# A change to a kernel

A Trainium2 kernel in raw Bass. Each change is traced through the code before it is run; then its result is given, and at the end why.

## The inputs

The reference program's inputs, by name, type and shape:

~~~text
L0_attn_x: float32 [2, 2048, 128]
L0_attn_Wq: float32 [128, 128]
L0_attn_Wk: float32 [128, 128]
L0_attn_Wv: float32 [128, 128]
L0_attn_Wo: float32 [128, 128]
L0_attn_delta: float32 [128]
L0_attn_G1: float32 [128, 64]
L0_attn_G2: float32 [64, 128]
L0_attn_norm_w: float32 [128]
L0_ffn_wqkv: float32 [2, 128, 1536]
L0_ffn_q_scale: float32 [2, 64]
L0_ffn_k_scale: float32 [2, 64]
L0_ffn_wo: float32 [2, 512, 128]
L0_ffn_ln_g: float32 [2, 128]
L0_ffn_ln_b: float32 [2, 128]
L0_ffn_w1: float32 [2, 128, 682]
L0_ffn_b1: float32 [2, 682]
L0_ffn_w2: float32 [2, 341, 128]
L0_ffn_b2: float32 [2, 128]
L0_c: float32 [2, 128]
L0_wmod: float32 [128, 768]
L1_attn_W_A: float32 [16, 128]
L1_attn_W_V: float32 [128, 128]
L1_attn_W_O: float32 [128, 128]
L1_attn_b_O: float32 [128]
L1_ffn_gate_w: float32 [16, 128]
L1_ffn_expert_w: float32 [16, 128, 128]
L1_ffn_expert_b: float32 [16, 128]
L1_c: float32 [2, 128]
L1_wmod: float32 [128, 768]
~~~

## The kernel

This version passes the check below. Parts that the changes do not touch are left out, as marked.

~~~python
from contextlib import ExitStack
import concourse.bass as bass
import numpy as np
from concourse import mybir
F32 = mybir.dt.float32
BF16 = mybir.dt.bfloat16
U32 = mybir.dt.uint32
ALU = mybir.AluOpType
ACT = mybir.ActivationFunctionType
AX_X = mybir.AxisListType.X
P = 128
B, T, E = 2, 2048, 128
NT = T // P
TILES = B * NT
# ... lines 15 to 23 left out
DEPTH, WH, WD, WIN = 2, 8, 64, 64
INNER = WH * WD
# ... lines 26 to 29 left out
CH, CD = 16, 8
# ... lines 31 to 33 left out
        self.sem, self.names, self.n = sem, names, 0
# ... lines 35 to 39 left out
    def at(self, name, i):
        if isinstance(i, int):
            i = min(i, TILES - 1)
        return (i + self.base + PRIMED) * len(self.names) + self.names.index(name) + 1
# ... lines 44 to 46 left out
def pipeline(eng, stages, n=TILES):
    lag = max(k for _, k in stages)
    start = -(-lag // RING) * RING
    for s in range(start):
        for f, k in stages:
            if 0 <= s - k:
                f(s - k, (s - k) % RING)
    with eng.Fori(0, (n - start) // RING) as j:
        for u in range(RING):
            for f, k in stages:
                f(j * RING + (start + u - k), (start + u - k) % RING)
    for s in range(n, n + lag):
        for f, k in stages:
            if s - k < n:
                f(s - k, (s - k) % RING)
# ... lines 62 to 67 left out
class Core:
# ... lines 69 to 79 left out
    def sb(self, ctx):
        return lambda name, shape, dt=F32: ctx.enter_context(self.nc.sbuf_tensor(name, shape, dt))
    def steps(self, ctx, name, *names):
        return Steps(ctx.enter_context(self.nc.semaphore(name)), *names)
    def sem(self, ctx, name):
        return ctx.enter_context(self.nc.semaphore(name))
SA, CA, GA, SB, CB, GB = range(6)
def setup(c):
    nc, inp = c.nc, c.inp
    with ExitStack() as ctx:
# ... lines 90 to 102 left out
        with nc.Block() as block:
# ... lines 104 to 113 left out
            def _(act):
                act.wait_ge(loaded, 16 * (LOADS + 1))
                nc.scalar.activation(ex[:, :], cT[:, :], ACT.Exp, scale=-1.0).then_inc(act_done, 1)
            @block.vector
            def _(dve):
# ... lines 119 to 128 left out
                for r in range(4):
                    dve.wait_ge(pe_done, r + 1)
                    for h, (lo, hi) in enumerate(((0, 512), (512, 768))):
                        nc.vector.tensor_copy(flat[:, r, lo:hi], c.bank[2 * r + h][:, 0:hi - lo]).then_inc(vec, 1)
# ... lines 133 to 160 left out
        st = sb(f"{tag}_st", [P, TILES, 6])
# ... lines 162 to 192 left out
def modulate(c, eng, st, rows, i, block, shift, scale):
    b = i // NT
    eng.tensor_tensor(rows, rows, c.mod[:, block, b, scale, :], ALU.mult).then_inc(st("scaled"), 1)
    eng.wait_ge(st.sem, st.at("scaled", i))
    eng.tensor_tensor(rows, rows, c.mod[:, block, b, shift, :], ALU.add).then_inc(st("shifted"), 1)
def linear_attention(c):
# ... lines 199 to 202 left out
    with ExitStack() as ctx:
# ... lines 204 to 221 left out
        last = ring("last", 1)
# ... lines 223 to 229 left out
        og, osq, oT = ring("og", E), ring("osq", E), ring("oT", E)
        ms, rr = ring("ms", GH), ring("rr", GH)
        loaded, pre = c.sem(ctx, "la_loaded"), c.sem(ctx, "la_pre")
        st = lambda name, *names: c.steps(ctx, "la_" + name, *names)
        v_norm = st("v_norm", "norm", "scaled", "shifted")
        p_h, a_h = st("p_h", "hT"), st("a_h", "hT")
# ... lines 236 to 239 left out
        v_kq = st("v_kq", "cum", "last", "k", "q")
# ... lines 241 to 255 left out
        p_oT, a_oT = st("p_oT", "oT"), st("a_oT", "oT")
        p_wo, v_x = st("p_wo", "wo"), st("v_x", "x")
        every = [v_norm, p_h, a_h, p_proj, a_proj, v_clip, a_sig, v_kq, g_dist, v_abs, a_dec, v_qk, g_qk, p_att,
                 v_att, a_kend, a_gate, p_out, v_state, a_sq, v_ms, g_rr, v_on, p_oT, a_oT, p_wo, v_x]
# ... lines 260 to 284 left out
        with nc.Block() as block:
            @block.vector
            def _(dve):
# ... lines 288 to 296 left out
                def keys(i, u):
# ... lines 298 to 301 left out
                    nc.vector.tensor_scalar(last[:, u, :], cum[:, u, P - 1:P], -1.0, None, ALU.mult)\
                      .then_inc(v_kq("last"), 1)
# ... lines 304 to 329 left out
                def update(i, u):
                    dve.wait_ge(p_out.sem, p_out.at("state", i))
                    for h in range(GH):
                        s = slice(GD * h, GD * h + GD)
# ... lines 334 to 351 left out
                def residual(i, u):
# ... lines 353 to 355 left out
                pipeline(dve, [(keys, 2), (update, 4), (normed, 5), (absolute, 2), (levels, 3), (clip, 1),
                               (scaled, 2), (mean_square, 4), (norm, 0), (residual, 5)])
            @block.gpsimd
            def _(gp):
                def distances(i, u):
                    gp.wait_ge(v_kq.sem, v_kq.at("cum", i))
                    for k, h in enumerate(HALVES):
                        blocks = cum[:, u, :].rearrange("p (n w) -> p n w", w=2 * h)
                        nc.gpsimd.tensor_tensor(dist[:, u, k, :].rearrange("p (n w) -> p n w", w=2 * h), blocks,
                                                blocks[:, :, h - 1:h].broadcast_to([P, P // (2 * h), 2 * h]),
# ... lines 366 to 377 left out
                pipeline(gp, [(distances, 2), (ends, 2), (inverse_rms, 4)])
            @block.scalar
            def _(act):
                def kend_rows(i, u):
                    act.wait_ge(p_att.sem, p_att.at("gate", i))
                    nc.scalar.activation(kendT[:, u, :], tr[:, 0:P], ACT.Copy).then_inc(a_kend("kendT"), 1)
                    nc.scalar.activation(eg[:, u, :], tr[:, 2 * P:3 * P], ACT.Exp, scale=-1.0)\
# ... lines 385 to 388 left out
                def o_columns(i, u):
                    act.wait_ge(p_oT.sem, p_oT.at("oT", i))
                    nc.scalar.activation(oT[:, u, :], tr[:, P:2 * P], ACT.Copy).then_inc(a_oT("oT"), 1)
                def decays(i, u):
                    act.wait_ge(v_kq.sem, v_kq.at("last", i))
                    nc.scalar.activation(dstart[:, u, :], cum[:, u, :], ACT.Exp, scale=-1.0,
                                         bias=reset[:, bass.ds(i, 1)]).then_inc(a_dec("start"), 1)
                    nc.scalar.activation(dend[:, u, :], cum[:, u, :], ACT.Exp, bias=last[:, u, :])\
                      .then_inc(a_dec("end"), 1)
                    act.wait_ge(g_dist.sem, g_dist.at("d0", i))
                    nc.scalar.activation(dec[:, u, 0, :], dist[:, u, 0, :], ACT.Exp, scale=-1.0)\
# ... lines 400 to 404 left out
                def projections(i, u):
                    act.wait_ge(p_proj.sem, p_proj.at("g1", i))
                    nc.scalar.activation(ex[:, u, 0, :], proj[:, 0:P], ACT.Exp, bias=delta[:, 0:1], scale=-1.0)\
                      .then_inc(a_proj("exz"), 1)
                    nc.scalar.activation(ex[:, u, 1, :], proj[:, P:2 * P], ACT.Exp, scale=-1.0)\
                      .then_inc(a_proj("exy"), 1)
                    nc.scalar.activation(y[:, u, :], proj[:, P:2 * P], ACT.Copy).then_inc(a_proj("y"), 1)
                    nc.scalar.activation(v[:, u, :], proj[:, 2 * P:3 * P], ACT.Copy).then_inc(a_proj("v"), 1)
                    nc.scalar.activation(g1T[0:GD, u, :], proj[0:GD, 3 * P:4 * P], ACT.Copy)\
                      .then_inc(a_proj("g1"), 1)
                def sigmoids(i, u):
# ... lines 416 to 418 left out
                    nc.scalar.activation(sg[:, u, :, :], ln[:, u, :, :], ACT.Exp, scale=-1.0).then_inc(a_sig("sg"), 1)
                def gate(i, u):
# ... lines 421 to 423 left out
                    nc.scalar.activation(sgate[:, u, :], lg[:, u, :], ACT.Exp, scale=-1.0).then_inc(a_gate("sg"), 1)
                def h_columns(i, u):
                    act.wait_ge(p_h.sem, p_h.at("hT", i))
                    nc.scalar.activation(hT[:, u, :], small[:, 0:P], ACT.Copy).then_inc(a_h("hT"), 1)
                nc.scalar.preload_act_table_set("natural_log_exp_and_others")
                pipeline(act, [(kend_rows, 3), (square, 4), (o_columns, 5), (decays, 2), (projections, 1),
                               (gate, 3), (sigmoids, 1), (h_columns, 0)])
            @block.tensor
            def _(pe):
                def output(i, u):
# ... lines 434 to 437 left out
                    for h in range(GH):
                        m = nc.tensor.matmul(out[:, GD * h:GD * h + GD], attn[:, u, h, :],
                                             v[:, u, GD * h:GD * h + GD], start=False, stop=True,
                                             skip_group_check=True)
# ... lines 442 to 445 left out
                def scores(i, u):
                    pe.wait_ge(v_qk.sem, v_qk.at("ke", i))
                    for k in range(NLEV):
                        pe.wait_ge(v_att.sem, v_att.at("m3" if k < 4 else "m4", i - 1))
                        for h in range(GH):
                            s = slice(GD * h, GD * h + GD)
# ... lines 452 to 457 left out
                    pe.wait_ge(a_oT.sem, a_oT.at("oT", i - 3))
# ... lines 459 to 461 left out
                def o_turn(i, u):
                    pe.wait_ge(a_kend.sem, a_kend.at("eg", i + 2))
                    pe.wait_ge(v_on.sem, v_on.at("on", i))
                    nc.tensor.transpose(tr[:, P:2 * P], og[:, u, :], c.ident[:, :]).then_inc(p_oT("oT"), 1)
                def project(i, u):
                    pe.wait_ge(a_h.sem, a_h.at("hT", i))
# ... lines 468 to 476 left out
                def o_project(i, u):
                    pe.wait_ge(a_oT.sem, a_oT.at("oT", i))
                    pe.wait_ge(a_h.sem, a_h.at("hT", i + 4))
                    nc.tensor.matmul(small[:, 0:P], oT[:, u, :], wog[:, i // NT, :], start=True, stop=True)\
                      .then_inc(p_wo("wo"), 1)
                def h_turn(i, u):
                    pe.wait_ge(v_norm.sem, v_norm.at("shifted", i))
                    pe.wait_ge(v_x.sem, v_x.at("x", i - 5))
                    pe.wait_ge(a_h.sem, a_h.at("hT", i - 1))
                    nc.tensor.transpose(small[:, 0:P], rows[:, u, :], c.ident[:, :]).then_inc(p_h("hT"), 1)
                pipeline(pe, [(output, 4), (scores, 3), (o_turn, 5), (project, 1), (o_project, 5), (h_turn, 0)])
def start_layers(c, y):
    nc = c.nc
    with ExitStack() as ctx:
        v_norm = c.steps(ctx, "sl_norm", "norm", "scaled", "shifted")
        with nc.Block() as block:
            @block.gpsimd
            def _(gp):
                prime(gp, [v_norm])
            @block.vector
            def _(dve):
                dve.wait_ge(v_norm.sem, PRIMED * 3)
                with dve.Fori(0, TILES) as i:
                    normalize(c, v_norm, y[:, i, :], i)
                    dve.wait_ge(v_norm.sem, v_norm.at("norm", i))
                    modulate(c, nc.vector, v_norm, y[:, i, :], i, 0, SB, CB)
def end_layers(c, y):
    nc = c.nc
    with ExitStack() as ctx:
        done = c.sem(ctx, "el_done")
        with nc.Block() as block:
            @block.vector
            def _(dve):
                for b in range(B):
                    t = slice(b * NT, b * NT + NT)
                    nc.vector.tensor_tensor(y[:, t, :], y[:, t, :], rows_bc(c.mod[:, 0, b, GB, :], NT), ALU.mult)\
                      .then_inc(done, 1)
                    dve.wait_ge(done, 2 * b + 1)
                    nc.vector.tensor_tensor(c.x[:, t, :], c.x[:, t, :], y[:, t, :], ALU.add).then_inc(done, 1)
def windowed_attention(c, y, ctx):
    nc, inp, bk = c.nc, c.inp, c.bank
    sb = c.sb(ctx)
    wqkv = sb("wa_wqkv", [P, 3 * INNER])
    wo = sb("wa_wo", [P, INNER // P, E])
    tabs = sb("wa_tabs", [P, 4, NT, WD])
    scales = sb("wa_scales", [P, 4, WD])
    bias32 = sb("wa_bias32", [P, 2, P])
    bias = sb("wa_bias", [P, 2, P], BF16)
    identb = sb("wa_identb", [P, P], BF16)
    keep = sb("wa_keep", [P, TILES + 1])
    ring = lambda name, *shape: sb("wa_" + name, [P, RING, *shape])
    rows, hT = ring("rows", E), ring("hT", P + 1)
    ks = ring("v", INNER)
    vm = ring("vm", INNER)
    pair = lambda name, *shape: sb("wa_" + name, [P, 2, *shape])
    sq = pair("sq", 2, INNER)
    ss, rn, rq = ring("ss", 2 * WH), ring("rn", 2 * WH), ring("rq", WH)
# ... lines 534 to 540 stand in the diff
    ob, oT = pair("o", INNER), pair("oT", INNER // P, P)
    loaded, pre = c.sem(ctx, "wa_loaded"), c.sem(ctx, "wa_pre")
    st = lambda name, *names: c.steps(ctx, "wa_" + name, *names)
    g_stage = st("g_stage", "rows")
    p_h, a_h = st("p_h", "hT"), st("a_h", "lo", "hi", "carry")
    p_qkv = st("p_qkv", "q", "k", "v")
    a_sq = st("a_sq", "q", "k", "v")
    v_rot = st("v_rot", "q1", "q2", "q3", "k1", "k2", "k3")
    v_ss = st("v_ss", "sum", "clip")
# ... lines 550 to 558 stand in the diff
    v_o = st("v_o", "rrs", "o")
    p_oT, a_oT = st("p_oT", "oT"), st("a_oT", "oT")
    p_wo, v_y = st("p_wo", "wo"), st("v_y", "y")
    every = [g_stage, p_h, a_h, p_qkv, a_sq, v_rot, v_ss, g_rot, v_scale, p_turn, a_turn, p_sim, v_max, a_exp,
             p_pT, a_pT, p_pv, v_o, p_oT, a_oT, p_wo, v_y]
    def prepare():
        with nc.Block() as block:
            @block.gpsimd
            def _(gp):
                prime(gp, every)
                nc.gpsimd.memset(kbT[...], 0.0)
                nc.gpsimd.memset(vm[...], 0.0)
                nc.gpsimd.memset(hT[...], 0.0)
            @block.sync
            def _(sp):
                for t, name in ((bias32, "window_bias"), (keep, "batch_keep")):
                    sp.dma_start(t[...], inp[name]).then_inc(loaded, 16)
            @block.vector
            def _(dve):
                nc.vector.tensor_copy(identb[:, :], c.ident[:, :]).then_inc(pre, 1)
                dve.wait_ge(loaded, 32)
                nc.vector.tensor_copy(bias[...], bias32[...]).then_inc(pre, 1)
                dve.wait_ge(pre, 2)
    def load_layer(l):
        n = 10
        with nc.Block() as block:
            @block.sync
            def _(sp):
                li = bass.ds(l, 1)
                sp.dma_start(tabs[...], inp["rotations"]).then_inc(loaded, 16)
                for k, name in enumerate(("L0_ffn_q_scale", "L0_ffn_k_scale")):
                    row = inp[name][li, :]
                    h = WD // 2
                    for dst, lo in ((scales[:, 2 * k, :], 0), (scales[:, 2 * k + 1, 0:h], h),
                                    (scales[:, 2 * k + 1, h:WD], 0)):
                        w = dst.shape[1]
                        sp.dma_start(dst, row[:, lo:lo + w].broadcast_to([P, w])).then_inc(loaded, 16)
                sp.dma_start(wqkv[:, :], inp["L0_ffn_wqkv"][li, :, :].rearrange("a e n -> (a e) n"))\
                  .then_inc(loaded, 16)
                sp.dma_start(wo[...], inp["L0_ffn_wo"][li, :, :].rearrange("a (c p) e -> p (a c) e", p=P))\
                  .then_inc(loaded, 16)
            @block.vector
            def _(dve):
                dve.wait_ge(loaded, l * (16 * 9) + 16 * 11)
                for k in range(4):
                    nc.vector.tensor_tensor(tabs[:, k, :, :], tabs[:, k, :, :], rows_bc(scales[:, k, :], NT),
                                            ALU.mult).then_inc(pre, 1)
                dve.wait_ge(pre, 4 * l + 6)
                dve.nop(nofuse=True)
    def run(l):
        for s in every:
            s.base = l * TILES
        q_bank, k_bank, v_bank, hw_bank, turn_bank, even, odd, o_bank = bk
        heads = lambda ap: ap.rearrange("p (h d) -> p h d", d=WD)
        with nc.Block() as block:
            @block.gpsimd
            def _(gp):
                def stage(i, u):
                    gp.wait_ge(g_rot.sem, g_rot.at("vhi", i - 4))
                    gp.nop(nofuse=True)
                    nc.gpsimd.tensor_copy(rows[:, u, :], y[:, i, :]).then_inc(g_stage("rows"), 1)
                def rotate(i, u):
                    gp.wait_ge(g_rot.sem, g_rot.at("vhi", i - 1))
                    gp.wait_ge(v_rot.sem, v_rot.at("q3", i))
                    nc.gpsimd.tensor_tensor(qr[:, u, :], qr[:, u, :], tmp[:, u % 2, 0, :], ALU.add)\
                      .then_inc(g_rot("q"), 1)
                    gp.wait_ge(v_ss.sem, v_ss.at("clip", i))
                    nc.gpsimd.tensor_tensor(rn[:, u, :], ss[:, u, :], c.minus_half[:, 0:2 * WH], ALU.pow)\
                      .then_inc(g_rot("pow"), 1)
                    gp.wait_ge(v_rot.sem, v_rot.at("k3", i))
                    nc.gpsimd.tensor_tensor(kr[:, u, :], kr[:, u, :], tmp[:, u % 2, 1, :], ALU.add)\
                      .then_inc(g_rot("k"), 1)
                    gp.wait_ge(a_sq.sem, a_sq.at("v", i))
                    gp.wait_ge(g_rot.sem, g_rot.at("k", i))
                    gp.nop(nofuse=True)
                    nc.gpsimd.tensor_copy(vm[0:WIN, u, :], ks[0:WIN, u, :]).then_inc(g_rot("vlo"), 1)
                    gp.wait_ge(g_rot.sem, g_rot.at("vlo", i))
                    gp.wait_ge(p_pv.sem, p_pv.at("o", i - 3))
                    gp.nop(nofuse=True)
                    nc.gpsimd.tensor_copy(vm[WIN:P, (u + 1) % RING, :], ks[WIN:P, u, :]).then_inc(g_rot("vhi"), 1)
                pipeline(gp, [(stage, 0), (rotate, 3)])
            @block.vector
            def _(dve):
                def rotate(i, u):
                    for k, (name, bank, dst) in enumerate((("q", q_bank, qr), ("k", k_bank, kr))):
                        src, out, cross = heads(bank), heads(dst[:, u, :]), heads(tmp[:, u % 2, k, :])
                        cos, sin = tabs[:, 2 * k, i % NT, :], tabs[:, 2 * k + 1, i % NT, :]
                        h = WD // 2
                        dve.wait_ge(a_sq.sem, a_sq.at(name, i))
                        nc.vector.tensor_tensor(out, src, rows_bc(cos, WH), ALU.mult).then_inc(v_rot(name + "1"), 1)
                        nc.vector.tensor_tensor(cross[:, :, 0:h], src[:, :, h:WD], rows_bc(sin[:, 0:h], WH),
                                                ALU.mult).then_inc(v_rot(name + "2"), 1)
                        nc.vector.tensor_tensor(cross[:, :, h:WD], src[:, :, 0:h], rows_bc(sin[:, h:WD], WH),
                                                ALU.mult).then_inc(v_rot(name + "3"), 1)
                def norms(i, u):
                    nc.vector.tensor_reduce(ss[:, u, :], sq[:, u % 2, :, :].rearrange("p a (h d) -> p (a h) d", d=WD),
                                            AX_X, ALU.add).then_inc(v_ss("sum"), 1)
                    dve.wait_ge(v_ss.sem, v_ss.at("sum", i))
                    nc.vector.tensor_scalar_max(ss[:, u, :], ss[:, u, :], 1e-24).then_inc(v_ss("clip"), 1)
                def scale(i, u):
                    dve.wait_ge(g_rot.sem, g_rot.at("pow", i))
                    nc.vector.tensor_scalar(rq[:, u, :], rn[:, u, 0:WH], QK_SCALE, None, ALU.mult)\
                      .then_inc(v_scale("rq"), 1)
                    dve.wait_ge(g_rot.sem, g_rot.at("k", i))
                    kh = heads(kr[:, u, :])
                    nc.vector.tensor_tensor(kh, kh, cols_bc(rn[:, u, WH:2 * WH], WD), ALU.mult)\
# ... lines 665 to 676 stand in the diff
                                                       op1=ALU.mult).then_inc(v_max(f"nb{r}"), 1)
                def output(i, u):
                    dve.wait_ge(a_exp.sem, a_exp.at(f"e{WH - 1}", i))
                    nc.vector.reciprocal(rrs[:, u, :], rs[:, u, :]).then_inc(v_o("rrs"), 1)
                    dve.wait_ge(v_o.sem, v_o.at("rrs", i))
                    dve.wait_ge(p_pv.sem, p_pv.at("o", i))
                    nc.vector.tensor_tensor(heads(ob[:, u % 2, :]), heads(o_bank), cols_bc(rrs[:, u, :], WD), ALU.mult)\
                      .then_inc(v_o("o"), 1)
# ... lines 685 to 691 stand in the diff
                    act.wait_ge(p_oT.sem, p_oT.at("oT", i))
                    nc.scalar.activation(oT[:, u % 2, :, :].rearrange("p c t -> p (c t)"), turn_bank, ACT.Copy)\
                      .then_inc(a_oT("oT"), 1)
                def squares(i, u):
                    for k, (name, bank) in enumerate((("q", q_bank), ("k", k_bank))):
                        act.wait_ge(p_qkv.sem, p_qkv.at(name, i))
                        nc.scalar.activation(sq[:, u % 2, k, :], bank, ACT.Square).then_inc(a_sq(name), 1)
                    act.wait_ge(p_qkv.sem, p_qkv.at("v", i))
                    nc.scalar.activation(ks[:, u, :], v_bank, ACT.Copy).then_inc(a_sq("v"), 1)
                def turned(name, dst):
                    def f(i, u):
                        act.wait_ge(p_turn.sem, p_turn.at(name, i))
# ... lines 704 to 711 stand in the diff
                    for r, (name, bank) in enumerate((("even", even), ("odd", odd))):
                        act.wait_ge(p_pT.sem, p_pT.at(name, i))
                        nc.scalar.activation(pT[:, u % 2, r, :, :].rearrange("p c t -> p (c t)"), bank, ACT.Copy)\
                          .then_inc(a_pT(name), 1)
                def h_columns(i, u):
                    h = E // 2
                    act.wait_ge(p_h.sem, p_h.at("hT", i))
                    nc.scalar.activation(hT[0:h, u, 0:P], hw_bank[0:h, 0:P], ACT.Copy).then_inc(a_h("lo"), 1)
                    nc.scalar.activation(hT[h:P, u, 1:P + 1], hw_bank[h:P, 0:P], ACT.Copy).then_inc(a_h("hi"), 1)
                    act.wait_ge(a_h.sem, a_h.at("hi", i - 1))
                    nc.scalar.activation(hT[h:P, u, 0:1], hT[h:P, (u - 1) % RING, P:P + 1], ACT.Copy,
                                         scale=keep[h:P, bass.ds(i, 1)]).then_inc(a_h("carry"), 1)
                def exps(i, u):
                    for h in (*range(0, WH, 2), *range(1, WH, 2)):
                        bank = (even, odd)[h % 2]
                        act.wait_ge(v_max.sem, v_max.at(f"nb{h % 2}", i))
                        nc.scalar.activation(pr[:, u % 2, h, :], bank[:, P * (h // 2):P * (h // 2) + P], ACT.Exp,
# ... lines 729 to 741 stand in the diff
                    m.then_inc(p_oT("oT"), 1)
                def qkv(i, u):
                    pe.wait_ge(a_h.sem, a_h.at("carry", i))
                    for k, (name, bank) in enumerate((("q", q_bank), ("k", k_bank), ("v", v_bank))):
                        if name == "v":
                            pe.wait_ge(a_sq.sem, a_sq.at("v", i - 1))
                        else:
                            pe.wait_ge(v_rot.sem, v_rot.at(name + "3", i - 1))
                        nc.tensor.matmul(bank, hT[:, u, 0:P], wqkv[:, INNER * k:INNER * k + INNER], start=True,
# ... lines 751 to 757 stand in the diff
                        m = nc.tensor.matmul(hw_bank[:, 0:E], oT[:, u % 2, k, :], wo[:, k, :], start=k == 0,
                                             stop=k == n - 1)
                    m.then_inc(p_wo("wo"), 1)
# ... lines 761 to 767 stand in the diff
                    m.then_inc(p_turn("qT"), 1)
                def turn_p(i, u):
                    for r, (name, bank) in enumerate((("even", even), ("odd", odd))):
                        pe.wait_ge(a_exp.sem, a_exp.at(f"e{WH - 2 + r}", i))
                        for k in range(WH // 2):
                            m = nc.tensor.transpose(bank[:, P * k:P * k + P], pr[:, u % 2, 2 * k + r, :],
                                                    c.ident[:, :])
                        m.then_inc(p_pT(name), 1)
                def turn_k(i, u):
                    pe.wait_ge(v_scale.sem, v_scale.at("k", i))
                    pe.wait_ge(a_turn.sem, a_turn.at("qT", i))
                    for k in range(WH // 2):
                        m = nc.tensor.transpose(turn_bank[:, P * k:P * k + P], kr[:, u, P * k:P * k + P],
                                                c.ident[:, :])
                    m.then_inc(p_turn("kT"), 1)
                def values(i, u):
                    pe.wait_ge(a_pT.sem, a_pT.at("odd", i))
                    pe.wait_ge(v_o.sem, v_o.at("o", i - 1))
                    pe.wait_ge(g_rot.sem, g_rot.at("vlo", i))
                    for h in range(WH):
                        p, d = pT[:, u % 2, h % 2, h // 2, :], slice(WD * h, WD * h + WD)
                        nc.tensor.matmul(o_bank[0:WIN, d], p[:, 0:WIN], vm[:, u, d], start=True, stop=True)
                        m = nc.tensor.matmul(o_bank[WIN:P, d], p[:, WIN:P], ks[:, u, d], start=True, stop=True)
# ... lines 791 to 819 stand in the diff
    sb = c.sb(ctx)
    w1 = sb("ml_w1", [P, 2 * HID])
    w2 = sb("ml_w2", [P, len(HCH), E])
    b1 = sb("ml_b1", [P, 2, len(HCH)])
    lng = sb("ml_ln", [P, 2])
    keep = sb("ml_keep", [P, TILES + 1])
    ring = lambda name, *shape: sb("ml_" + name, [P, RING, *shape])
    rows, hT, hn, hnT = ring("rows", E), ring("hT", P + 1), ring("hn", E), ring("hnT", P)
    st6, mv, rstd = ring("st6", 6), ring("mv", 2), ring("rstd", 1)
    gl, mT = ring("gelu", len(HCH), P), ring("mT", len(HCH), P)
    loaded = c.sem(ctx, "ml_loaded")
    st = lambda name, *names: c.steps(ctx, "ml_" + name, *names)
    g_stage = st("g_stage", "rows")
    p_h, a_h = st("p_h", "hT"), st("a_h", "lo", "hi", "carry")
    p_back = st("p_back", "h")
    v_ln = st("v_ln", "stats", "aggr", "eps")
    g_ln = st("g_ln", "pow")
    v_hn = st("v_hn", "hn")
    p_hn, a_hn = st("p_hn", "hnT"), st("a_hn", "hnT")
    p_up = st("p_up", "g", "a")
    a_gelu = st("a_gelu", "g0", "g1", "g2")
    v_mul = st("v_mul", "m0", "m1", "m2")
    p_down, v_y = st("p_down", "y"), st("v_y", "y")
    every = [g_stage, p_h, a_h, p_back, v_ln, g_ln, v_hn, p_hn, a_hn, p_up, a_gelu, v_mul, p_down, v_y]
    LAST, WL = len(HCH) - 1, HCH[-1][1]
    def prepare():
        with nc.Block() as block:
            @block.gpsimd
            def _(gp):
                prime(gp, every)
                nc.gpsimd.memset(hT[...], 0.0)
                nc.gpsimd.memset(mT[...], 1.0)
            @block.sync
            def _(sp):
                sp.dma_start(keep[...], inp["batch_keep"]).then_inc(loaded, 16)
                sp.wait_ge(loaded, 16)
    def load_layer(l):
        with nc.Block() as block:
            @block.sync
            def _(sp):
                li = bass.ds(l, 1)
                sp.dma_start(w1[:, :], inp["L0_ffn_w1"][li, :, :].rearrange("a e n -> (a e) n")).then_inc(loaded, 16)
                w2d = inp["L0_ffn_w2"][li, :, :].rearrange("a n e -> (a n) e")
                b1d = inp["L0_ffn_b1"][li, :].rearrange("a n -> n a")
                for k, (lo, w) in enumerate(HCH):
                    sp.dma_start(w2[0:w, k, :], w2d[lo:lo + w, :]).then_inc(loaded, 16)
                    for g in range(2):
                        sp.dma_start(b1[0:w, g, k:k + 1], b1d[g * HID + lo:g * HID + lo + w, :]).then_inc(loaded, 16)
                sp.dma_start(w2[WL:WL + 1, LAST, :], inp["L0_ffn_b2"][li, :]).then_inc(loaded, 16)
# ... lines 869 to 872 left out
    def run(l):
# ... lines 874 to 876 left out
        with nc.Block() as block:
            @block.gpsimd
            def _(gp):
# ... lines 880 to 886 left out
                pipeline(gp, [(stage, 0), (inverse_std, 1)])
            @block.vector
            def _(dve):
# ... lines 890 to 909 left out
                def residual(i, u):
                    dve.wait_ge(p_down.sem, p_down.at("y", i))
                    nc.vector.tensor_tensor(y[:, i, :], y[:, i, :], y_bank[:, 0:E], ALU.add).then_inc(v_y("y"), 1)
                pipeline(dve, [(statistics, 1), (residual, 3), (multiply, 2), (normalize, 1)])
            @block.scalar
            def _(act):
                def h_columns(i, u):
                    h = E // 2
                    act.wait_ge(p_h.sem, p_h.at("hT", i))
                    nc.scalar.activation(hT[0:h, u, 0:P], h_bank[0:h, 0:P], ACT.Copy).then_inc(a_h("lo"), 1)
                    nc.scalar.activation(hT[h:P, u, 1:P + 1], h_bank[h:P, 0:P], ACT.Copy).then_inc(a_h("hi"), 1)
                    act.wait_ge(a_h.sem, a_h.at("hi", i - 1))
                    nc.scalar.activation(hT[h:P, u, 0:1], hT[h:P, (u - 1) % RING, P:P + 1], ACT.Copy,
                                         scale=keep[h:P, bass.ds(i, 1)]).then_inc(a_h("carry"), 1)
                def hn_columns(i, u):
                    act.wait_ge(p_hn.sem, p_hn.at("hnT", i))
                    nc.scalar.activation(hnT[:, u, :], hn_bank[:, 0:P], ACT.Identity, scale=lng[:, 0:1],
# ... lines 927 to 933 left out
                pipeline(act, [(hn_columns, 2), (h_columns, 0), (gelu, 2)])
            @block.tensor
            def _(pe):
# ... lines 937 to 940 left out
                def down(i, u):
                    pe.wait_ge(v_mul.sem, v_mul.at("m2", i))
                    pe.wait_ge(v_y.sem, v_y.at("y", i - 1))
# ... lines 944 to 948 left out
                def turn_back(i, u):
                    pe.wait_ge(a_h.sem, a_h.at("carry", i))
                    pe.wait_ge(v_hn.sem, v_hn.at("hn", i - 1))
                    nc.tensor.transpose(back_bank[:, 0:P], hT[:, u, 0:P], c.ident[:, :]).then_inc(p_back("h"), 1)
                def turn_h(i, u):
                    pe.wait_ge(g_stage.sem, g_stage.at("rows", i))
                    pe.wait_ge(a_h.sem, a_h.at("carry", i - 1))
                    nc.tensor.transpose(h_bank[:, 0:P], rows[:, u, :], c.ident[:, :]).then_inc(p_h("hT"), 1)
                def up(i, u):
                    pe.wait_ge(a_hn.sem, a_hn.at("hnT", i))
                    for name, bank, off in (("g", g_bank, HID), ("a", a_bank, 0)):
# ... lines 960 to 963 left out
                        for k, (lo, w) in enumerate(HCH):
                            m = nc.tensor.matmul(bank[0:w, P * k:P * k + P], w1[:, off + lo:off + lo + w],
                                                 hnT[:, u, :], start=True, stop=True)
                        m.then_inc(p_up(name), 1)
                pipeline(pe, [(turn_hn, 2), (turn_back, 1), (down, 3), (turn_h, 0), (up, 2)])
    return prepare, load_layer, run
def causal_convolution(c):
    nc, inp, bk = c.nc, c.inp, c.bank
    PAIRS = B * CH
    with ExitStack() as ctx:
# ... lines 974 to 984 left out
        rows, hT, orow, oT = (ring(n, w) for n, w in (("rows", P), ("hT", 2 * P), ("orow", P), ("oT", P)))
        toep = ring("toep", T)
        zpad = nc.dram_tensor("cv_zpad", (PAIRS, P + T), F32).ap()
        loaded, turned, evac = c.sem(ctx, "cv_loaded"), c.sem(ctx, "cv_turned"), c.sem(ctx, "cv_evac")
        pre, vec, spread = c.sem(ctx, "cv_pre"), c.sem(ctx, "cv_vec"), c.sem(ctx, "cv_spread")
        expo = c.sem(ctx, "cv_exp")
        st = lambda name, *names: c.steps(ctx, "cv_" + name, *names)
        v_norm = st("v_norm", "norm", "scaled", "shifted")
        p_h, a_h = st("p_h", "hT"), st("a_h", "hT")
        p_zv, a_zv = st("p_zv", "z", "v"), st("a_zv", "z", "v")
        p_conv, v_conv = st("p_conv", "o"), st("v_conv", "o")
        g_o, p_oT, a_oT, p_wo = st("g_o", "rows"), st("p_oT", "oT"), st("a_oT", "oT"), st("p_wo", "wo")
        v_x = st("v_x", "bias", "x")
        toep_in = [c.sem(ctx, f"cv_toep_in{u}") for u in range(RING)]
        with nc.Block() as block:
# ... lines 1000 to 1007 left out
            def _(gp):
                prime(gp, [v_norm, p_h, a_h, p_zv, a_zv, p_conv, v_conv, g_o, p_oT, a_oT, p_wo, v_x])
                nc.gpsimd.memset(zeros[:, :], 0.0)
            @block.tensor
            def _(pe):
# ... lines 1013 to 1015 left out
                nc.tensor.transpose(bk[0][:, 2 * P:2 * P + CH], w_in[0:CH, 2, :], c.ident[0:CH, 0:CH])\
                  .then_inc(turned, 1)
            @block.vector
            def _(dve):
                dve.wait_ge(turned, 1)
# ... lines 1021 to 1028 left out
        with nc.Block() as block:
            @block.vector
            def _(dve):
# ... lines 1032 to 1036 left out
                pipeline(dve, [(norm, 0)])
            @block.tensor
            def _(pe):
                def turn_h(i, u):
                    pe.wait_ge(v_norm.sem, v_norm.at("shifted", i))
                    pe.wait_ge(a_h.sem, a_h.at("hT", i - 1))
# ... lines 1043 to 1045 left out
                def project(i, u):
                    pe.wait_ge(a_h.sem, a_h.at("hT", i))
# ... lines 1048 to 1052 left out
                pipeline(pe, [(turn_h, 0), (project, 1)])
            @block.scalar
            def _(act):
                def h_columns(i, u):
                    act.wait_ge(p_h.sem, p_h.at("hT", i))
                    nc.scalar.activation(hT[:, u, :], bk[0][:, 0:2 * P], ACT.Copy).then_inc(a_h("hT"), 1)
                def outputs(i, u):
                    act.wait_ge(p_zv.sem, p_zv.at("v", i))
                    zflat = zs[:, :, :].rearrange("h b t -> h (b t)")
                    nc.scalar.activation(zflat[:, bass.ds(i * P, P)], bk[1][0:CH, 0:P], ACT.Copy,
                                         scale=float(CD ** -0.5)).then_inc(a_zv("z"), 1)
                    nc.scalar.activation(vall[:, i, :], bk[1][:, P:2 * P], ACT.Copy).then_inc(a_zv("v"), 1)
                pipeline(act, [(outputs, 1), (h_columns, 0)])
# ... lines 1066 to 1090 left out
        with nc.Block() as block:
            @block.sync
            def _(sp):
# ... lines 1094 to 1097 left out
                pipeline(sp, [(fetch, 0)], n=PAIRS)
                sp.nop(nofuse=True)
            @block.tensor
            def _(pe):
                def convolve(s, u):
# ... lines 1103 to 1105 left out
                    for m in range(NT):
                        v = vall[:, bass.ds(b * NT, NT - m), bass.ds(h * CD, CD)]
                        mm = nc.tensor.matmul(bk[u % 2][:, CD * m:P].rearrange("p (n d) -> p n d", d=CD),
                                              toep[:, u, P * m:P * m + P], v, start=m == 0, stop=True,
                                              skip_group_check=True)
                    mm.then_inc(p_conv("o"), 1)
                pipeline(pe, [(convolve, 0)], n=PAIRS)
            @block.vector
            def _(dve):
# ... lines 1115 to 1120 left out
                pipeline(dve, [(keep, 0)], n=PAIRS)
        with nc.Block() as block:
            @block.gpsimd
            def _(gp):
                def stage(i, u):
                    gp.wait_ge(p_oT.sem, p_oT.at("oT", i - RING))
                    gp.nop(nofuse=True)
                    nc.gpsimd.tensor_copy(orow[:, u, :], oall[:, i, :]).then_inc(g_o("rows"), 1)
                pipeline(gp, [(stage, 0)])
            @block.tensor
            def _(pe):
                def turn_o(i, u):
                    pe.wait_ge(g_o.sem, g_o.at("rows", i))
                    pe.wait_ge(a_oT.sem, a_oT.at("oT", i - 1))
                    nc.tensor.transpose(bk[0][:, 0:P], orow[:, u, :], c.ident[:, :]).then_inc(p_oT("oT"), 1)
                def project(i, u):
                    pe.wait_ge(a_oT.sem, a_oT.at("oT", i))
                    pe.wait_ge(v_x.sem, v_x.at("x", i - 1))
                    nc.tensor.matmul(bk[1][:, 0:P], oT[:, u, :], wog[:, i // NT, :], start=True, stop=True)\
                      .then_inc(p_wo("wo"), 1)
                pipeline(pe, [(turn_o, 0), (project, 1)])
            @block.scalar
            def _(act):
                def o_columns(i, u):
                    act.wait_ge(p_oT.sem, p_oT.at("oT", i))
                    nc.scalar.activation(oT[:, u, :], bk[0][:, 0:P], ACT.Copy).then_inc(a_oT("oT"), 1)
                pipeline(act, [(o_columns, 0)])
            @block.vector
            def _(dve):
                def residual(i, u):
# ... lines 1151 to 1155 left out
                pipeline(dve, [(residual, 1)])
def experts(c, out_ap):
    nc, inp, bk = c.nc, c.inp, c.bank
    with ExitStack() as ctx:
# ... lines 1160 to 1174 left out
        loaded, turned, pre = c.sem(ctx, "ex_loaded"), c.sem(ctx, "ex_turned"), c.sem(ctx, "ex_pre")
        copied, moved, stored = c.sem(ctx, "ex_copied"), c.sem(ctx, "ex_moved"), c.sem(ctx, "ex_stored")
        st = lambda name, *names: c.steps(ctx, "ex_" + name, *names)
        v_norm, g_norm = st("v_norm", "norm"), st("g_norm", "scaled", "shifted")
        p_h, a_h = st("p_h", "hT"), st("a_h", "hT")
        p_gate = st("p_gate", "logits")
        v_max, a_exp = st("v_max", "max", "neg"), st("a_exp", "exp")
# ... lines 1182 to 1185 left out
        every = [v_norm, p_h, a_h, p_gate, v_max, a_exp, v_top, p_up, v_relu, a_relu, v_out, g_norm,
                 g_out]
        with nc.Block() as block:
# ... lines 1189 to 1215 left out
            def _(pe):
                pe.wait_ge(loaded, 64)
                for e in range(NE):
                    m = nc.tensor.transpose(bk[e // 4][:, P * (e % 4):P * (e % 4) + P], w_in[:, e, :], c.ident[:, :])
                    if e % 4 == 3:
                        m.then_inc(turned, 1)
                nc.tensor.transpose(bk[4][:, 0:NE], gate_in[...], c.ident[0:NE, 0:NE]).then_inc(turned, 1)
            @block.scalar
            def _(act):
                for k in range(NE // 4):
                    act.wait_ge(turned, k + 1)
                    nc.scalar.activation(wT[:, BANK * k:BANK * k + BANK], bk[k], ACT.Copy).then_inc(copied, 1)
                act.wait_ge(turned, NE // 4 + 1)
                nc.scalar.activation(gateT[...], bk[4][:, 0:NE], ACT.Copy).then_inc(copied, 1)
        h_bank, gate_bank = bk[6], bk[7]
        with nc.Block() as block:
            @block.vector
            def _(dve):
# ... lines 1234 to 1236 left out
                def gate_max(i, u):
                    dve.wait_ge(p_gate.sem, p_gate.at("logits", i))
                    nc.vector.tensor_reduce(zmax[:, u, :], gate_bank[:, 0:NE], AX_X, ALU.max)\
                      .then_inc(v_max("max"), 1)
                    dve.wait_ge(v_max.sem, v_max.at("max", i))
                    nc.vector.tensor_scalar(zneg[:, u, :], zmax[:, u, :], -1.0, None, ALU.mult)\
                      .then_inc(v_max("neg"), 1)
# ... lines 1244 to 1284 left out
                pipeline(dve, [(relu, 4), (norm, 0), (choose, 3), (total_of, 5), (gate_max, 2)])
            @block.gpsimd
            def _(gp):
# ... lines 1288 to 1290 left out
                def residual(i, u):
# ... lines 1292 to 1297 left out
                pipeline(gp, [(shift, 0), (residual, 5)])
            @block.tensor
            def _(pe):
                def turn_h(i, u):
                    pe.wait_ge(g_norm.sem, g_norm.at("shifted", i))
                    pe.wait_ge(a_h.sem, a_h.at("hT", i - 1))
                    nc.tensor.transpose(h_bank[:, 0:P], rows[:, u, :], c.ident[:, :]).then_inc(p_h("hT"), 1)
                def gate(i, u):
                    pe.wait_ge(a_h.sem, a_h.at("hT", i))
# ... lines 1307 to 1317 left out
                pipeline(pe, [(turn_h, 1), (gate, 2), (up, 3)])
            @block.scalar
            def _(act):
                def h_columns(i, u):
                    act.wait_ge(p_h.sem, p_h.at("hT", i))
                    nc.scalar.activation(hT[:, u, :], h_bank[:, 0:P], ACT.Copy).then_inc(a_h("hT"), 1)
                def gate_exp(i, u):
                    act.wait_ge(v_max.sem, v_max.at("neg", i))
                    nc.scalar.activation(prob[:, u, :], gate_bank[:, 0:NE], ACT.Exp, bias=zneg[:, u, :],
                                         accum_out=zsum[:, u, :]).then_inc(a_exp("exp"), 1)
                def relu(i, u):
                    act.wait_ge(v_top.sem, v_top.at("w", i))
                    act.wait_ge(v_out.sem, v_out.at("sum", i - 2))
                    for e in range(NE // 2, NE):
                        act.wait_ge(p_up.sem, p_up.at(f"bank{e // 4}", i))
                        nc.scalar.activation(yw[:, u % 2, e, :], bk[e // 4][:, P * (e % 4):P * (e % 4) + P], ACT.Relu,
                                             scale=w[:, u, e:e + 1]).then_inc(a_relu(f"e{e}"), 1)
                nc.scalar.preload_act_table_set("natural_log_exp_and_others")
                pipeline(act, [(relu, 4), (h_columns, 1), (gate_exp, 2)])
# ... lines 1337 to 1390 left out
def shape_constants():
# ... lines 1392 to 1401 left out
    q, k = np.arange(WIN)[:, None], np.arange(WIN)[None, :]
    own, before, none = np.where(k <= q, 0.0, NEG), np.where(k >= q, 0.0, NEG), np.full((WIN, WIN), NEG)
# ... lines 1404 to 1407 left out
    half = np.arange(0, WD, 2, dtype=f32)
    t = np.arange(T, dtype=f32)
    freq = t[:, None] * (f32(1) / np.power(f32(10000), half / f32(WD)))[None, :]
    base = ((half + f32(0.4 * WD)) / f32(1.4 * WD)).astype(np.float64)
    scale = base[None, :] ** ((t - T // 2) / f32(WIN // 2))[:, None].astype(np.float64)
    cos, sin = np.cos(freq.astype(np.float64)), np.sin(freq.astype(np.float64))
    tabs = [np.concatenate(p, 1) for p in ((cos * scale, cos * scale), (-sin * scale, sin * scale),
                                           (cos / scale, cos / scale), (-sin / scale, sin / scale))]
    rot = np.stack(tabs).astype(f32).reshape(4, NT, P, WD).transpose(2, 0, 1, 3)
# ... lines 1417 to 1438 left out
~~~

## The check

Each version is built for the chip and then run in the instruction-level simulator with its race detector on. The run must end, and the outputs must be finite and agree with the reference within bounds. A version can fail by a data race, a semaphore race, a deadlock, NaN or inf, wrong values, a read of memory that it has not written, or a refusal by the build. The simulator fills memory that was never written with NaN and refuses most reads of bytes that still belong to an earlier tile. The race detector takes semaphore waits and drains, with what follows from them, as order. Queue order serves between TensorE's matmuls and transposes, except in the row-tile case below; on another engine it does not order a compute instruction's write after an earlier compute instruction's read, whatever the distance. It also counts as data races, when nothing orders them, two engines on one PSUM bank and 32-partition quadrant, reads included; two matmuls from different row tiles of one tiling mode into one bank and quadrant; and two Pool instructions in which different Q7 cores both read or both write the same 16 partitions, the cores being counted from each operand's start partition. A wait on an engine's compute instruction covers its earlier compute instructions. Most reads of SBUF or PSUM bytes last written under another tensor's name are refused, padding included.

## Change 1, to the kernel above

~~~diff
--- before.py
+++ after.py
@@ -534,7 +534,7 @@
     qr, kr = ring("qr", INNER), ring("kr", INNER)
     tmp = pair("tmp", 2, INNER)
     qT, kT = pair("qT", WH // 2, P), pair("kT", WH // 2, P)
-    kbT = pair("kbT", WH // 2, WIN)
+    kbT = pair("kbT", WH // 2, P)
     mx, nb, rs, rrs = (ring(n, WH) for n in ("mx", "nb", "rs", "rrs"))
     pr = pair("p", WH, P)
     pT = pair("pT", 2, WH // 2, P)
@@ -550,9 +550,9 @@
     g_rot = st("g_rot", "q", "pow", "k", "vlo", "vhi")
     v_scale = st("v_scale", "rq", "k")
     p_turn = st("p_turn", "qT", "kT")
-    a_turn = st("a_turn", "qT", "kT", "kbT")
+    a_turn = st("a_turn", "qT", "kT", "kfT", "kbT")
     p_sim = st("p_sim", "even", "odd")
-    v_max = st("v_max", "m0", "m1", "nb0", "nb1")
+    v_max = st("v_max", "m0", "nb0", "m1", "nb1")
     a_exp = st("a_exp", *[f"e{h}" for h in (*range(0, WH, 2), *range(1, WH, 2))])
     p_pT, a_pT = st("p_pT", "even", "odd"), st("a_pT", "even", "odd")
     p_pv = st("p_pv", "o")
@@ -665,12 +665,11 @@
                       .then_inc(v_scale("k"), 1)
                 def row_max(i, u):
                     m = mx[:, u, :].rearrange("p (h r) -> p r h", r=2)
+                    by_parity = lambda t: t[:, u, :].rearrange("p (h r) -> p r h", r=2)
                     for r, (name, bank) in enumerate((("even", even), ("odd", odd))):
                         dve.wait_ge(p_sim.sem, p_sim.at(name, i))
                         nc.vector.tensor_reduce(m[:, r, :], bank.rearrange("p (h k) -> p h k", k=P), AX_X, ALU.max)\
                           .then_inc(v_max(f"m{r}"), 1)
-                    by_parity = lambda t: t[:, u, :].rearrange("p (h r) -> p r h", r=2)
-                    for r in range(2):
                         dve.wait_ge(v_max.sem, v_max.at(f"m{r}", i))
                         nc.vector.scalar_tensor_tensor(out=by_parity(nb)[:, r, :], in0=m[:, r, :], scalar=-1.0,
                                                        in1=by_parity(rq)[:, r, :], op0=ALU.mult,
@@ -685,7 +684,7 @@
                 def residual(i, u):
                     dve.wait_ge(p_wo.sem, p_wo.at("wo", i))
                     nc.vector.tensor_tensor(y[:, i, :], y[:, i, :], hw_bank[:, 0:E], ALU.add).then_inc(v_y("y"), 1)
-                pipeline(dve, [(row_max, 5), (scale, 4), (rotate, 2), (norms, 2), (output, 6), (residual, 7)])
+                pipeline(dve, [(row_max, 5), (scale, 4), (output, 7), (rotate, 2), (norms, 2), (residual, 8)])
             @block.scalar
             def _(act):
                 def o_columns(i, u):
@@ -704,8 +703,10 @@
                         nc.scalar.activation(dst[:, u % 2, :, :].rearrange("p c t -> p (c t)"), turn_bank, ACT.Copy)\
                           .then_inc(a_turn(name), 1)
                         if name == "kT":
-                            last = turn_bank.rearrange("p (c t) -> p c t", t=P)[:, :, WIN:P]
-                            nc.scalar.activation(kbT[:, (u + 1) % 2, :, :], last, ACT.Copy,
+                            blocks = turn_bank.rearrange("p (c t) -> p c t", t=P)
+                            nc.scalar.activation(kbT[:, u % 2, :, 0:WIN], blocks[:, :, 0:WIN], ACT.Copy)\
+                              .then_inc(a_turn("kfT"), 1)
+                            nc.scalar.activation(kbT[:, (u + 1) % 2, :, WIN:P], blocks[:, :, WIN:P], ACT.Copy,
                                                  scale=keep[:, bass.ds(i + 1, 1)]).then_inc(a_turn("kbT"), 1)
                     return f
                 def p_columns(i, u):
@@ -729,13 +730,13 @@
                                              bias=nb[:, u, h:h + 1], scale=rq[:, u, h:h + 1],
                                              accum_out=rs[:, u, h:h + 1]).then_inc(a_exp(f"e{h}"), 1)
                 nc.scalar.preload_act_table_set("natural_log_exp_and_others")
-                pipeline(act, [(exps, 5), (turned("qT", qT), 4), (squares, 2), (turned("kT", kT), 4),
-                               (p_columns, 5), (h_columns, 1), (o_columns, 7)])
+                pipeline(act, [(turned("qT", qT), 4), (exps, 5), (squares, 2), (turned("kT", kT), 4),
+                               (p_columns, 5), (h_columns, 1), (o_columns, 8)])
             @block.tensor
             def _(pe):
                 def turn_o(i, u):
                     pe.wait_ge(v_o.sem, v_o.at("o", i))
-                    pe.wait_ge(a_turn.sem, a_turn.at("kbT", i + 3))
+                    pe.wait_ge(a_turn.sem, a_turn.at("kbT", i + 4))
                     for k in range(INNER // P):
                         m = nc.tensor.transpose(turn_bank[:, P * k:P * k + P], ob[:, u % 2, P * k:P * k + P],
                                                 c.ident[:, :])
@@ -751,7 +752,7 @@
                                          stop=True).then_inc(p_qkv(name), 1)
                 def project(i, u):
                     pe.wait_ge(a_oT.sem, a_oT.at("oT", i))
-                    pe.wait_ge(a_h.sem, a_h.at("carry", i + 6))
+                    pe.wait_ge(a_h.sem, a_h.at("carry", i + 7))
                     pe.wait_ge(v_y.sem, v_y.at("y", i - 1))
                     n = INNER // P
                     for k in range(n):
@@ -761,7 +762,7 @@
                 def turn_q(i, u):
                     pe.wait_ge(g_rot.sem, g_rot.at("q", i))
                     pe.wait_ge(a_turn.sem, a_turn.at("kbT", i - 1))
-                    pe.wait_ge(a_oT.sem, a_oT.at("oT", i - 4))
+                    pe.wait_ge(a_oT.sem, a_oT.at("oT", i - 5))
                     for k in range(WH // 2):
                         m = nc.tensor.transpose(turn_bank[:, P * k:P * k + P], qr[:, u, P * k:P * k + P],
                                                 c.ident[:, :])
@@ -791,29 +792,26 @@
                     m.then_inc(p_pv("o"), 1)
                 def turn_h(i, u):
                     pe.wait_ge(g_stage.sem, g_stage.at("rows", i))
-                    pe.wait_ge(v_y.sem, v_y.at("y", i - 7))
+                    pe.wait_ge(v_y.sem, v_y.at("y", i - 8))
                     pe.wait_ge(a_h.sem, a_h.at("carry", i - 1))
                     nc.tensor.transpose(hw_bank[:, 0:P], rows[:, u, :], c.ident[:, :]).then_inc(p_h("hT"), 1)
                 def scores(i, u):
-                    pe.wait_ge(a_turn.sem, a_turn.at("kT", i))
+                    pe.wait_ge(a_turn.sem, a_turn.at("kbT", i))
                     lo, hi = slice(0, WIN), slice(WIN, P)
                     n = WH // 2
                     for r, (name, bank) in enumerate((("even", even), ("odd", odd))):
                         pe.wait_ge(a_pT.sem, a_pT.at(name, i - 1))
                         heads_of = bank.rearrange("p (h k) -> p h k", k=P)
+                        s = slice(WD * r, WD * r + WD)
                         nc.tensor.matmul(heads_of, identb[:, :], rows_bc(bias[:, (i % NT + NT - 1) // NT, :], n),
                                          start=True, stop=False, skip_group_check=True)
-                        s = slice(WD * r, WD * r + WD)
                         for h in range(n):
-                            dst, q, k, kb = heads_of[:, h, :], qT[s, u % 2, h, :], kT[s, u % 2, h, :], \
-                                kbT[s, u % 2, h, :]
-                            for out, a, b in ((dst[:, lo], q, k[:, lo]), (dst[hi, hi], q[:, hi], k[:, hi]),
-                                              (dst[lo, hi], q[:, lo], kb)):
-                                m = nc.tensor.matmul(out, a, b, start=False, stop=h == n - 1,
-                                                     skip_group_check=True)
+                            for part, k in ((lo, kbT), (hi, kT)):
+                                m = nc.tensor.matmul(heads_of[part, h, :], qT[s, u % 2, h, part], k[s, u % 2, h, :],
+                                                     start=False, stop=h == n - 1, skip_group_check=True)
                         m.then_inc(p_sim(name), 1)
-                pipeline(pe, [(turn_q, 4), (qkv, 2), (turn_k, 4), (turn_p, 5), (turn_h, 1), (turn_o, 7),
-                              (values, 5), (project, 7), (scores, 4)])
+                pipeline(pe, [(turn_q, 4), (values, 6), (qkv, 2), (turn_k, 4), (turn_p, 5), (turn_h, 1),
+                              (turn_o, 8), (project, 8), (scores, 4)])
     return prepare, load_layer, run
 def gated_mlp(c, y, ctx):
     nc, inp, bk = c.nc, c.inp, c.bank
~~~

### Trace

**Step 1, the hunks in order.**
- `kbT` becomes `[P,2,4,128]`: 4096 B per partition instead of 2048.
- `a_turn` gains `kfT` (4 increments per tile). `v_max` is renamed in the order m0, nb0, m1, nb1.
- `row_max` interleaves each reduce with its `nb`.
- DVE: `output` lag 6→7 and moved before `rotate`; `residual` 7→8.
- ACT: a third copy after `kT` fills `kbT[...,0:WIN]`; `kbT` goes to columns WIN:P. `turned("qT")` moves before `exps`; `o_columns` 7→8.
- PE wait offsets: `turn_o` i+4, `project` i+7, `turn_q` i−5, `turn_h` i−8.
- `scores` waits on `kbT` and issues two matmuls per head instead of three.
- PE list: `values` 5→6 and second; `turn_o` and `project` lag 8.

The line that sets RING is not printed. The `stage` wait of i−4 and the `i - RING` wait elsewhere fit RING = 4. PRIMED is not printed either.

**Step 2, do the counters match program order?** ACT increments for tile i: qT, kT, kfT, kbT, in the order of the names. `turned("qT", i)` runs at trip s=i+4, and `turned("kT", i)` later in the same trip, so the four stay consecutive. With base 0 and PRIMED=p, `kbT` of tile 0 is 4p+4, the fourth increment. DVE issues m0, nb0, m1, nb1, exactly the new list. `exps` even heads wait for nb0 and odd heads for nb1. Both counts are consistent.

**Step 3, are the scores the same numbers?** Old: rows 0:64 see columns 0:64 from `k[:, lo]` and 64:128 from `kb`; rows 64:128 see both halves of `k`. New: part `lo` multiplies `qT[s,·,h,0:64]` by all 128 columns of `kbT`, whose 0:64 is this tile's `kfT` and whose 64:128 was written by tile i−1 into slot `(u+1)%2`. Part `hi` multiplies `qT[...,64:128]` by `kT`. Every product is the same. Shapes are stationary [64,64], moving [64,128], output [64,128], within the 512 column limit. Output starts at partition 0 or 64, operands at 0 or 64: legal tile positions.

Does accumulation hold? The bias matmul with `start=True` covers 128 partitions × 512 columns and sets all bits; the rest use `start=False`, so they add, as the Trainium skill states for PSUM. The `even` bank takes only row tile 0 and the `odd` bank only row tile 64, so two row tiles of the 64×64 mode never share a bank. The 128-row bias matmul is of another mode.

**Step 4, is every byte of `kbT` written before use, and not overwritten early?** Tile 0 slot 0 has WIN:P zero from `nc.gpsimd.memset(kbT[...], 0.0)` and 0:WIN from `kfT(0)`. Tile 1 slot 1 has WIN:P from `kbT(0)`. Tile 31 (u=3) writes slot 0 with keep column 32, as before, for the next layer. `scores(i)` waits for `kbT(i)`, which covers kT(i), kfT(i) and kbT(i−1).

Overwrites: `kbT(i)` hits the slot `scores(i−1)` reads. ACT waits on `p_turn` kT(i), from `turn_k(i)` at PE trip i+4; `scores(i−1)` ran at trip i+3, so it is covered. `qT(i)` waits on `turn_q(i)`, trip i+4, after `scores(i−2)` at i+2. Safe even with `turned("qT")` moved first.

**Step 5, does `values` at lag 6 outlive its ring slots?** `ks[i%4]` is rewritten by `squares(i+4)` after `p_qkv` "v" of i+4, from PE trip i+6. In that trip the list runs turn_q, `values(i)`, then `qkv(i+4)`, so the read is covered. The Pool's `vhi(i)` read of `ks` is covered because `turn_q(i+2)` waited for g_rot q(i+2). `vm[0:WIN]` for tile i replaces what `values(i−4)` read, and `rotate(i−1)` had already waited `p_pv` i−4. `vhi(i)` waits `p_pv` i−3 itself. `pT[i%2]`: `p_columns(i)` waits on `turn_p(i)`, trip i+5, after `values(i−2)` at i+4.

**Step 6, `ob`: can `output(i)` overwrite what `turn_o(i−2)` reads?** `output(i)` waits `p_pv` of i, but at trip i+6 `values(i)` precedes `turn_o(i−2)`, so that wait does not cover it. DVE trip i+6 ended with `residual(i−2)`, which waits `p_wo` i−2 from `project(i−2)`, issued after `turn_o(i−2)`. The same holds in the drain: `output(30)` at trip 37 follows `residual(28)` at 36. `dve.wait_ge(p_wo.sem, p_wo.at("wo", i))` closes it.

**Step 7, the small rings.** `rs[i%4]` is read by `output(i)` at trip i+7; `exps(i+4)` writes it after nb0(i+4), DVE trip i+9. `rrs`: `output(i−3)`'s `p_pv` wait implies `v_o` "o" of i−4. `nb0` reads `rq` without a direct wait, but p_sim even ← kbT ← turn_k ← `v_scale` "k", after rq. `nb` and `mx` of i−4 are covered through `a_pT` of i−1.

`oT[i%2]`: `o_columns(i)` waits `turn_o(i)` at trip i+8, after `project(i−2)` at i+6.

**Step 8, shared banks.**
- `turn_bank`: turn_q(j+4), turn_k(j+4), turn_o(j) in trip j+8. `turn_k` waits qT, `turn_o` waits kbT(j+4), and the next `turn_q(j+5)` waits `a_oT` j. Each ACT read is finished first.
- `hw_bank`: `project(j)` at j+8 waits carry(j+7), whose `turn_h(j+7)` is earlier in that trip; `turn_h(j+8)` waits `v_y` j.
- `even`: ACT reads after nb0, itself after m0 completed; DVE then reads `odd`. `turn_p` waits e6 and e7. No two engines overlap.
- `o_bank`: `values(i)` waits `v_o` i−1.

**Step 9, deadlock at trip s.** PE `values(s−6)` needs DVE `output(s−7)` of the same trip. DVE first does row_max(s−5), needing PE scores from trip s−1, then scale(s−4), needing Pool trip s−1; output needs `p_pv` s−7 from PE trip s−1. No loop. `exps(s−5)` needs nb of the same DVE trip. `turn_k(s−4)` needs qT from ACT, which is now first and needs only `turn_q(s−4)`, first on PE. `scores` needs kbT(s−4) after `squares`, whose `qkv` is earlier on PE. Pool `rotate(s−3)` needs `values(s−6)`, same trip, which needs nothing later from Pool.

Forward waits in the loop: project i≤23, +7=30; the drain clips to 31.

**Step 10, priming.** `v_y.at("y", i - 8)` at i=0 is PRIMED−7. At PRIMED of 8 or more it is met by primed increments; at 7 or less it is a target of at most zero. The constant is unseen. Space grows by 2 KiB; the total cannot be formed.

**Step 11, weighing.** No fault was followed to the end. The riskiest access is the `ob` overwrite, closed by the `p_wo` wait in `residual`; next is `ks`, closed by putting `values` ahead of `qkv`. Remaining doubt lies with PRIMED and unseen allocations. The forecast is a pass.

Verdict before the run: it passes the check (chance of passing: 88 in 100).

### Result

The version passed the check.

## Why change 1 passed

A near version failed with a data race:

~~~text
RaceCondition: Single-core race (core 0)
READ(wa_kbT) without proper synchronization with prior op WRITE(wa_kbT) which is Activation instruction #630, but this READ is only synchronized with Activation instructions through #629.
Prior Instruction I-4504 : ACT Activation out=[dt.float32@wa_kbT_set:[[1024, 128], [128, 4], [1, 64]]] in=[dt.float32@psum_set+2048:[[4096, 128], [128, 4], [1, 64]], 0, 1, 0] func=ActivationFunctionType.Copy  update:S[wa_a_turn]++1
[cut]
~~~

From that version to this one (the hunks that bear on the fault; 5 others are left out):

~~~diff
--- before.py
+++ after.py
@@ -793,9 +793,9 @@
                 def turn_h(i, u):
                     pe.wait_ge(g_stage.sem, g_stage.at("rows", i))
-                    pe.wait_ge(v_y.sem, v_y.at("y", i - 7))
+                    pe.wait_ge(v_y.sem, v_y.at("y", i - 8))
                     pe.wait_ge(a_h.sem, a_h.at("carry", i - 1))
                     nc.tensor.transpose(hw_bank[:, 0:P], rows[:, u, :], c.ident[:, :]).then_inc(p_h("hT"), 1)
                 def scores(i, u):
-                    pe.wait_ge(a_turn.sem, a_turn.at("kT", i))
+                    pe.wait_ge(a_turn.sem, a_turn.at("kbT", i))
                     lo, hi = slice(0, WIN), slice(WIN, P)
                     n = WH // 2
~~~

The easiest place to break is the new operand of `scores`. Before the change, `kbT` of a slot was written, after the memset in `prepare`, only by the previous tile's `kbT` copy, which precedes this tile's `kT` on ACT, so `a_turn.at("kT", i)` covered it. Now `kbT[:, u % 2, :, 0:WIN]` is filled by the `kfT` copy, issued after `kT` of the same tile. The line that holds is `pe.wait_ge(a_turn.sem, a_turn.at("kbT", i))`: the count covers kT, kfT and kbT of tile i, and kbT of tile i−1.

The near version kept the wait on `"kT"`. Its message fits this: the prior write is an ACT Copy into `wa_kbT` at offset 0, `[128, 4], [1, 64]`, read from `psum_set+2048` with scale 1 and updating `wa_a_turn`, which is the `kfT` copy into slot 0. The read is synchronized through #629 while the write is #630, one instruction short. The message cuts off the reader; it is likely the `lo` matmul of `scores`.

The deciding rule comes from the check and the message: a wait on an engine's compute instruction covers its compute instructions up to the counted one, not the next. The Trainium skill agrees that engines run independently and order only through semaphores.

On a chip. No chip run of this version is shown, and a pass in the simulator leaves that open.

The trace in hindsight. Step 4 decided it: `scores(i)` "waits for `kbT(i)`, which covers kT(i), kfT(i) and kbT(i−1)". Recounted: `kbT` of tile 0 at 4p+4; `residual(i−2)` on DVE trip i+6, ahead of `output(i)` on i+7; loop bound 23, plus 7 is 30; `v_y` target PRIMED−7. Step 11 ranked the `ob` overwrite and `ks` above the operand on which the near version failed. Steps 1, 4, 5, 7 and 10 leaned on RING or PRIMED, whose values are not printed. The pass settles, for the simulator, the doubt over PRIMED and unseen allocations.

To carry over. When an operand gains a part written by a new producer instruction, recheck that the consumer's wait names a step at or after that producer in its engine's order; a wait that covered the old part can stop one instruction short.
